# A change to a kernel

A Trainium2 kernel in raw Bass. Each change is traced through the code before it is run; then its result is given, and at the end why.

## The inputs

From the reference program:

~~~python
kernel_name = 'mk_gnn_preln_d4_gnn_r32_1c4498'
~~~

The reference program's inputs, by name, type and shape:

~~~text
x: float32 [3125, 256]
src: int32 [53125]
dst: int32 [53125]
edge_type_64: int32 [53125]
edge_weight: float32 [53125]
L0_gnn_weight: float32 [256, 256]
L0_gnn_attn_l: float32 [4, 64]
L0_gnn_attn_r: float32 [4, 64]
L1_gnn_W1: float32 [256, 256]
L1_gnn_b1: float32 [256]
L1_gnn_W2: float32 [256, 256]
L1_gnn_b2: float32 [256]
L2_gnn_query_emb: float32 [256]
L2_gnn_Wq: float32 [256, 256]
L2_gnn_bq: float32 [256]
L2_gnn_Wk: float32 [256, 256]
L2_gnn_bk: float32 [256]
L2_gnn_Wv: float32 [256, 256]
L2_gnn_bv: float32 [256]
L2_gnn_rel_w: float32 [64, 64]
L2_gnn_Wo: float32 [256, 256]
L2_gnn_bo: float32 [256]
L2_gnn_gamma: float32 [256]
L2_gnn_beta: float32 [256]
L3_gnn_W1: float32 [4, 256, 256]
L3_gnn_b1: float32 [4, 256]
L3_gnn_W2: float32 [4, 256, 64]
L3_gnn_b2: float32 [4, 64]
L3_gnn_A1: float32 [4, 129, 129]
L3_gnn_ab1: float32 [4, 129]
L3_gnn_A2: float32 [4, 129, 1]
L3_gnn_ab2: float32 [4, 1]
~~~

## The kernel

This version passes the check below. Parts that the changes do not touch are left out, as marked.

~~~python
from contextlib import ExitStack
import concourse.bass as bass
from concourse import mybir
ALU = mybir.AluOpType
ACT = mybir.ActivationFunctionType
AX = mybir.AxisListType
F32 = mybir.dt.float32
BF16 = mybir.dt.bfloat16
I32 = mybir.dt.int32
N = 3125
D = 256
E = 53125
H = 4
HD = 64
NB = 25
NR = 125
REL = 64
ATT = 2 * HD + 1
HA = H * ATT
EC = 416
ELAST = E - 127 * EC
NKEY = NB + 1
UT = 2
NU = (E + NB * (128 * UT - 1)) // (128 * UT)
RING = 4
AHEAD = 3
NT = UT * (NU + 1 + AHEAD)
NIT = NU // RING
# ... lines 29 to 36 left out
        self.eng, self.sem, self.n, self.i, self.per, self.inner = eng, sem, 0, None, 0, 0
# ... lines 38 to 46 left out
        self.i, self.per, self.inner = i, per, 0
# ... lines 48 to 50 left out
class Phase:
# ... lines 52 to 56 left out
    def sb(self, name, shape, dt=F32):
        return self.ctx.enter_context(self.nc.sbuf_tensor(f"{self.name}_{name}", shape, dt))
    def psum(self, name, shape, dt=F32):
        return self.ctx.enter_context(self.nc.psum_tensor(f"{self.name}_{name}", shape, dt))
    def sem(self, name):
        self.sems.append(self.nc.alloc_semaphore(f"{self.name}_{name}"))
        return self.sems[-1]
# ... lines 64 to 69 left out
def at(i, k, c):
    return i * k + c
# ... lines 72 to 92 left out
def wait_for(eng, sem, value):
    if not isinstance(value, int) or value > 0:
        eng.wait_ge(sem, value)
def stage_indices(act, index, slots, got, staged):
    def body(i):
        for k in range(RING):
            wait_for(act, got[k], at(i, 16 * UT, 0))
            act.copy(slots[:, k, :], index[:, bass.ds((i * RING + k) * UT, UT)]).then_inc(staged, 1)
    each_round(act, NIT, body)
def in_slots(i, k, ahead):
    return i * RING + (k + ahead), (k + ahead) % RING
def stage_ahead(act, index, slots, got, staged, i, k, ahead=AHEAD):
# ... lines 105 to 115 stand in the diff
                                        bass.IndirectOffsetOnAxis(ap=slots[:, k, j:j + 1], axis=0)).then_inc(got[k], 16)
    each_round(pool, NIT, body)
def turned_tile(ps, j):
    return tile_slot(ps, j)[:, 0:2 * NR].rearrange("p (k n) -> p k n", k=2)
def turn_and_multiply(pe, slots, ident, ps_turned, turned_slots, weights, ps_product, sems):
    filled, turned, turned_taken, multiplied, product_taken = sems
    nw = len(weights)
    for s in (turned, turned_taken):
        pe.sem_inc(s, TG)
    for s in (multiplied, product_taken):
        pe.sem_inc(s, TG * nw)
    with pe.Fori(0, NB // TG) as g:
# ... lines 128 to 134 left out
        for j in range(TG):
            pe.wait_ge(turned_taken, at(g, TG, TG + j + 1))
            for m in range(nw):
# ... lines 138 to 142 left out
                last.then_inc(multiplied, 1)
def feed_products(dve, fill, take, slots, ps_turned, turned_slots, ps_product, sems, nw=1):
    filled, turned, turned_taken, multiplied, product_taken = sems
    with dve.Fori(0, NB // TG) as g:
        for j in range(TG):
            dve.wait_ge(turned, at(g, TG, j + 1))
            fill(g * TG + j, slots[:, j, :]).then_inc(filled, 1)
        for j in range(TG):
            dve.wait_ge(turned, at(g, TG, TG + j + 1))
            dve.wait_ge(multiplied, at(g, TG * nw, (j + 1) * nw))
            dve.tensor_copy(turned_slots[:, j, :, :], turned_tile(ps_turned, j)).then_inc(turned_taken, 1)
        for p in range(TG * nw):
            dve.wait_ge(multiplied, at(g, TG * nw, TG * nw + p + 1))
            take(g * TG + p // nw, p % nw, tile_slot(ps_product, p)[0:NR, :]).then_inc(product_taken, 1)
# ... lines 157 to 166 stand in the diff
    rec_dst = nc.dram_tensor("rec_dst", (128 * NT, RW), F32).ap()
    top = ExitStack()
    with top:
        c = {}
        c["x"] = top.enter_context(nc.sbuf_tensor("x_nodes", [NR, NB, D], F32))
        c["iota"] = top.enter_context(nc.sbuf_tensor("iota", [128, 256], F32))
        c["row"] = top.enter_context(nc.sbuf_tensor("row", [128, 1], F32))
        c["ident"] = top.enter_context(nc.sbuf_tensor("ident", [128, 128], F32))
        c["bucket"] = top.enter_context(nc.sbuf_tensor("bucket", [128, 2, NU + AHEAD], I32))
        sort_edges_and_layer_0(nc, t, c, rec_src, rec_dst)
        c["record"] = top.enter_context(nc.sbuf_tensor("edge_records", [128, 2, NT, RW], F32))
# ... lines 178 to 186 left out
def sort_edges_and_layer_0(nc, t, c, rec_src, rec_dst):
    with Phase(nc, "sort") as phase:
        sb, sem = phase.sb, phase.sem
        iota, row, ident, bucket = c["iota"], c["row"], c["ident"], c["bucket"]
# ... lines 191 to 194 left out
        before = sb("before", [128, 128])
# ... lines 196 to 198 left out
        count = arena[:, NKEY * EC:2 * NKEY * EC].rearrange("p (b e) -> p b e", b=NKEY)
# ... lines 200 to 228 left out
        ps = phase.psum("ps_counts", [128, 512], F32)
# ... lines 230 to 234 left out
        dstep = sem("dstep")
# ... lines 236 to 244 left out
        turned = sem("turned")
        turned_taken = sem("turned_taken")
        multiplied = sem("multiplied")
# ... lines 248 to 253 left out
        staged = sem("staged")
# ... lines 255 to 452 left out
def layer_1(nc, t, c, rec_src, rec_dst):
    tab_h = nc.dram_tensor("tab_h", (N, D), F32).ap()
    x, iota, ident = c["x"], c["iota"], c["ident"]
    with Phase(nc, "l1") as phase:
        sb, sem = phase.sb, phase.sem
        h = sb("h", [NR, NB, D])
        square = sb("square", [NR, NB, D])
        acc = sb("acc", [NR, NB, D + 1])
# ... lines 461 to 464 left out
        slots = sb("slots", [NR, TG, D])
        turned_slots = sb("turned_slots", [128, TG, 2, NR])
        idx_slot = sb("idx_slot", [128, RING, UT], I32)
        rows = sb("rows", [128, RING, UT, D + 1])
        sel = sb("sel", [128, RING, UT, 128])
        ps = phase.psum("ps", [128, 8, 512], F32)
        ps_turned, ps_product, ps_sum = ps[:, 0:4], ps[:, 4:7], ps[:, 0:4]
        records_loaded, w_loaded, w_turned, w_ready = sem("records_loaded"), sem("w_loaded"), sem("w_turned"), sem("w_ready")
        dstep, var_ready, std_ready, h_ready, h_stored = (sem(n) for n in ("dstep", "var_ready", "std_ready", "h_ready", "h_stored"))
        others_ready = sem("others_ready")
        dense = [[sem(f"{n}{k}") for n in ("filled", "turned", "turned_taken", "multiplied", "product_taken")] for k in range(2)]
        staged, apart, sel_ready, summed, added = (sem(n) for n in ("staged", "apart", "sel_ready", "summed", "added"))
        got = [sem(f"got{k}") for k in range(RING)]
# ... lines 478 to 509 left out
            def body(i):
                for k in range(RING):
                    pe.wait_ge(sel_ready, at(i, RING, k + 1))
                    wait_for(pe, added, at(i, RING, k + 1 - RING))
                    pe.wait_ge(got[k], at(i, 16 * UT, 16 * UT))
                    for j in range(UT):
                        last = pe.matmul(ps_sum[0:NR, k, 0:D + 1], sel[:, k, j, 0:NR], rows[:, k, j, :],
                                         start=(j == 0), stop=(j == UT - 1))
                    last.then_inc(summed, 1)
# ... lines 519 to 522 left out
        def _(dve):
# ... lines 524 to 532 left out
            dve.sem_inc(h_ready, 1)
# ... lines 534 to 538 left out
            step(dve.tensor_tensor(x[:], x[:], bias[:, 0, :].unsqueeze(1).to_broadcast([NR, NB, D]), ALU.add))
            feed_products(dve, lambda b, slot: dve.tensor_copy(slot, h[:, b, :]), add_to_x, slots, ps_turned, turned_slots, ps_product, dense[0])
            def body(i):
                for k in range(RING):
                    wait_for(dve, summed, at(i, RING, k + 1 - RING))
# ... lines 544 to 551 stand in the diff
            step(dve.tensor_scalar(total, acc[:, :, D], 1.0, None, ALU.max))
            step(dve.reciprocal(total, total))
            step(dve.tensor_tensor(acc[:, :, 0:D], acc[:, :, 0:D], wide(total), ALU.mult))
            feed_products(dve, lambda b, slot: dve.tensor_copy(slot, acc[:, b, 0:D]), add_to_x, slots, ps_turned, turned_slots, ps_product, dense[1])
def layer_2(nc, t, c):
    with Phase(nc, "l2") as phase:
        sb = phase.sb
# ... lines 559 to 561 left out
        b["score"] = sb("score", [128, NT, H])
        b["top"] = sb("top", [NR, NB, H])
# ... lines 564 to 568 left out
def layer_2_scores(nc, t, c, b):
    x, iota, ident = c["x"], c["iota"], c["ident"]
    record, bucket = c["record"][:, 1], c["bucket"][:, 1]
    with Phase(nc, "l2a") as phase:
        sb, sem = phase.sb, phase.sem
        h, v, score = b["h"], b["v"], b["score"]
# ... lines 575 to 579 left out
        rel = sb("rel", [REL, HD])
        rel_wide = sb("rel_wide", [REL, H, HD])
        slots = sb("slots", [NR, TG, D])
        turned_slots = sb("turned_slots", [128, TG, 2, NR])
        idx_slot = sb("idx_slot", [128, RING, UT], I32)
# ... lines 585 to 591 stand in the diff
        nodes_ready, k_stored, others_ready = sem("nodes_ready"), sem("k_stored"), sem("others_ready")
# ... lines 593 to 599 stand in the diff
        def _(sp):
            for k, name in enumerate("qkv"):
                sp.dma_start(w[:, k], t[f"L2_gnn_W{name}"].rearrange("(k p) d -> p k d", p=128)).then_inc(w_loaded, 16)
# ... lines 603 to 609 left out
        def _(pool):
            pool.wait_ge(k_stored, 32)
            gather_rows(pool, b["tab_k"], idx_slot, lambda k, j: rows[:, k, j, :], got, staged, apart, keys_ready)
        @block.scalar
        def _(act):
            act.wait_ge(var_ready, 1)
            act.activation(stats[:, 2, :], stats[:, 1, :], ACT.Sqrt).then_inc(std_ready, 1)
# ... lines 617 to 631 stand in the diff
            pe.wait_ge(w_loaded, 128)
            turn_and_multiply(pe, slots, ident, ps_turned, turned_slots, [w[:, k] for k in range(3)], ps_product, dense)
            pe.wait_ge(nodes_ready, 1)
            def turn(i, k, ahead):
                u, slot = in_slots(i, k, ahead)
                pe.wait_ge(sel_ready, at(i, RING, k + ahead + 1))
                wait_for(pe, sel_turned_ready, at(i, RING, k + ahead - 1))
                for j in range(UT):
                    for half in range(2):
                        last = pe.transpose(ps[:, slot % 2, (2 * j + half) * 128:(2 * j + half + 1) * 128],
# ... lines 642 to 665 stand in the diff
            step = Steps(dve, dstep)
            dve.memset(sel[:], 0.0)
            step(dve.memset(score[:], 0.0))
# ... lines 669 to 677 left out
            feed_products(dve, lambda n, slot: dve.tensor_tensor(slot, h[:, n, :], bias[:, 3, :], ALU.add),
                          lambda n, m, product: dve.tensor_tensor(nodes[m][:, n, :], product, bias[:, m, :], ALU.add),
                          slots, ps_turned, turned_slots, ps_product, dense, nw=3)
            dve.sem_inc(nodes_ready, 1)
            def select(i, k, ahead):
                u, slot = in_slots(i, k, ahead)
                wait_for(dve, sel_turned_ps, at(i, RING, k + ahead + 1 - RING))
                for j in range(UT):
                    tile = u * UT + j
# ... lines 687 to 705 stand in the diff
    record, bucket = c["record"][:, 1], c["bucket"][:, 1]
    parts = 3 * UT * H
    with Phase(nc, "l2b") as phase:
        sb, sem = phase.sb, phase.sem
# ... lines 710 to 716 left out
        barred = sb("barred", [128, 2, UT, 128], BF16)
        piece_rows = sb("piece_rows", [parts, 2, 128], BF16)
        unit_top = sb("unit_top", [NR, 2, H])
# ... lines 720 to 727 stand in the diff
            def body(i):
                for k in range(RING):
                    act.wait_ge(turned, at(i, RING, k + 1))
                    wait_for(act, laid, at(i, RING, k - 1))
                    act.activation(barred[:, k % 2], ps_turned[:, k % 2, 0:UT * 128].rearrange("p (j n) -> p j n", j=UT),
                                   ACT.Identity, bias=negative[:, 0:1], scale=BIG)
                    act.copy(piece_rows[:, k % 2], ps_turned[0:parts, k % 2, UT * 128:(UT + 1) * 128]).then_inc(rows_ready, 1)
            each_round(act, NIT, body)
        @block.tensor
        def _(pe):
            def turn(i, k, ahead):
                u, slot = in_slots(i, k, ahead)
                pe.wait_ge(sel_ready, at(i, RING, k + ahead + 1))
                wait_for(pe, rows_ready, at(i, RING, k + ahead - 1))
                for j in range(UT):
                    pe.transpose(ps_turned[:, slot % 2, j * 128:(j + 1) * 128], sel[:, slot, j, :], ident_b[:])
                pe.transpose(ps_turned[0:parts, slot % 2, UT * 128:(UT + 1) * 128], piece_slot[:, slot, :], ident_b[:]).then_inc(turned, 1)
            def body(i):
# ... lines 746 to 752 stand in the diff
                                  start=True, stop=False)
                        for hd in range(H):
                            last = pe.matmul(bank[:, hd * 128:(hd + 1) * 128], pick[:, j * H + hd, :], piece_rows[:, k % 2],
                                             start=False, stop=(hd == H - 1))
                    last.then_inc(laid, 1)
            turn(0, 0, 0)
            each_round(pe, NIT, body)
        @block.vector
        def _(dve):
# ... lines 762 to 777 left out
            def select(i, k, ahead):
                u, slot = in_slots(i, k, ahead)
                wait_for(dve, turned, at(i, RING, k + ahead + 1 - RING))
                dve.tensor_copy(piece_slot[:, slot, :], pieces[:, bass.ds(u, 1)].rearrange("p o n k -> p (o n k)"))
# ... lines 782 to 801 stand in the diff
    record, bucket = c["record"][:, 1], c["bucket"][:, 1]
    with Phase(nc, "l2c") as phase:
        sb, sem = phase.sb, phase.sem
        h, v, score, top = b["h"], b["v"], b["score"], b["top"]
        acc = sb("acc", [NR, NB, D + H])
# ... lines 807 to 810 left out
        slots = sb("slots", [NR, TG, D])
        turned_slots = sb("turned_slots", [128, TG, 2, NR])
        idx_slot = sb("idx_slot", [128, RING, UT], I32)
        rows = sb("rows", [128, RING, UT, D])
        sel = sb("sel", [128, RING, UT, 128])
        sel_turned = sb("sel_turned", [128, 2, UT, 128])
        shifted = sb("shifted", [128, 2, UT, H])
        weighted = sb("weighted", [128, RING, UT, D + H])
        ps = phase.psum("ps", [128, 8, 512], F32)
        ps_turned, ps_product = ps[:, 0:4], ps[:, 4:7]
        w_loaded, dstep, var_ready, std_ready = (sem(n) for n in ("w_loaded", "dstep", "var_ready", "std_ready"))
        dense = [sem(n) for n in ("filled", "turned", "turned_taken", "multiplied", "product_taken")]
        staged, apart, sel_ready, sel_turned_ps, sel_turned_ready = (
            sem(n) for n in ("staged", "apart", "sel_ready", "sel_turned_ps", "sel_turned_ready"))
        top_rows, shifted_ready, exp_ready, weighted_ready, summed, added = (
            sem(n) for n in ("top_rows", "shifted_ready", "exp_ready", "weighted_ready", "summed", "added"))
        got = [sem(f"got{k}") for k in range(RING)]
# ... lines 828 to 837 left out
        def _(act):
            def take(i, k, ahead):
                u, slot = in_slots(i, k, ahead)
                act.wait_ge(sel_turned_ps, at(i, RING, k + ahead + 1))
                wait_for(act, top_rows, at(i, RING, k + ahead - 1))
                act.copy(sel_turned[:, slot % 2], ps[:, slot % 2, 0:UT * 128].rearrange("p (j n) -> p j n", j=UT)).then_inc(sel_turned_ready, 1)
            def exponentials(i, k, ahead):
                u, slot = in_slots(i, k, ahead)
                act.wait_ge(shifted_ready, at(i, RING, k + ahead + 1))
                wait_for(act, summed, at(i, RING, k + ahead + 1 - RING))
                act.activation(weighted[:, slot, :, D:D + H], shifted[:, slot % 2], ACT.Exp, scale=1.0 / HD ** 0.5).then_inc(exp_ready, 1)
# ... lines 849 to 860 stand in the diff
            act.activation(stats[:, 2, :], stats[:, 1, :], ACT.Sqrt).then_inc(std_ready, 1)
        @block.tensor
        def _(pe):
            def turn(i, k, ahead):
                u, slot = in_slots(i, k, ahead)
                pe.wait_ge(sel_ready, at(i, RING, k + ahead + 1))
                wait_for(pe, sel_turned_ready, at(i, RING, k + ahead - 1))
# ... lines 868 to 899 stand in the diff
        def _(dve):
            step = Steps(dve, dstep)
            step(dve.memset(acc[:], 0.0))
            def select(i, k, ahead):
                u, slot = in_slots(i, k, ahead)
                wait_for(dve, summed, at(i, RING, k + ahead + 1 - RING))
                for j in range(UT):
                    last = select_nodes(dve, sel[:, slot, j, :], iota, record, u * UT + j)
                last.then_inc(sel_ready, 1)
            def shift(i, k, ahead):
                u, slot = in_slots(i, k, ahead)
                dve.wait_ge(top_rows, at(i, RING, k + ahead + 1))
                wait_for(dve, exp_ready, at(i, RING, k + ahead - 1))
                dve.tensor_tensor(shifted[:, slot % 2], score[:, bass.ds(u * UT, UT), :],
                                  ps[:, 2 + slot % 2, 0:UT * H].rearrange("p (j h) -> p j h", j=UT), ALU.subtract).then_inc(shifted_ready, 1)
            def weigh(i, k):
                dve.wait_ge(exp_ready, at(i, RING, k + 1))
                wait_for(dve, summed, at(i, RING, k + 1 - RING))
                dve.wait_ge(got[k], at(i, 16 * UT, 16 * UT))
                for j in range(UT):
                    last = dve.tensor_tensor(weighted[:, k, j, 0:D].rearrange("p (h d) -> p h d", h=H),
                                             rows[:, k, j, :].rearrange("p (h d) -> p h d", h=H),
# ... lines 922 to 938 stand in the diff
            step(dve.tensor_tensor(total, total, empty[:], ALU.add))
            step(dve.reciprocal(total, total))
            for n in range(NB):
                rest = v[:, n, :].rearrange("p (h d) -> p h d", h=H)
                sums = acc[:, n, 0:D].rearrange("p (h d) -> p h d", h=H)
                dve.tensor_tensor(rest, rest, empty[:, n, :].unsqueeze(2).to_broadcast([NR, H, HD]), ALU.mult)
# ... lines 945 to 959 left out
def layer_3(nc, t, c):
    with ExitStack() as ctx:
        b = {}
        b["tab_dst"] = nc.dram_tensor("tab_dst", (N, HA), F32).ap()
        b["tab_feats"] = nc.dram_tensor("tab_feats", (N, D), F32).ap()
        b["score"] = ctx.enter_context(nc.sbuf_tensor("l3_score", [128, NT, H], F32))
        with nc.sbuf_tensor("l3_hid_src", [NR + 1, NB, HA], F32) as hid_src:
# ... lines 967 to 970 left out
def layer_3_nodes(nc, t, c, b):
    x, ident = c["x"], c["ident"]
    hid_src = b["hid_src"]
    with Phase(nc, "l3a") as phase:
        sb, sem = phase.sb, phase.sem
# ... lines 976 to 983 left out
        slots = sb("slots", [NR, TG, D])
# ... lines 985 to 989 left out
        ps = phase.psum("ps", [128, 8, 512], F32)
        PARTS = ((0, 3), (3, 5))
        w_loaded, dstep, var_ready, std_ready = (sem(n) for n in ("w_loaded", "dstep", "var_ready", "std_ready"))
        bias_turned, bias_ready = sem("bias_turned"), sem("bias_ready")
        filled, turned, turned_taken, hidden_ps, hidden_ready, feats_ps, feats_ready, node_ps, node_taken = (
            sem(n) for n in ("filled", "turned", "turned_taken", "hidden_ps", "hidden_ready", "feats_ps", "feats_ready",
                             "node_ps", "node_taken"))
        rows_ready, rows_stored, edge_row_loaded = sem("rows_ready"), sem("rows_stored"), sem("edge_row_loaded")
# ... lines 998 to 1033 left out
            def body(g):
                for hd in range(H):
                    act.wait_ge(hidden_ps, at(g, H, hd + 1))
                    wait_for(act, feats_ps, at(g, H, hd))
                    for m in range(2):
                        for s, (lo, hi) in enumerate(PARTS):
                            last = act.activation(hidden[:, m, lo:hi, :], ps[:, 2 * m + s, 0:(hi - lo) * NR].rearrange("p (j n) -> p j n", n=NR),
                                                  ACT.Relu, bias=b1[:, hd, m:m + 1])
                    last.then_inc(hidden_ready, 1)
                    take_feats(g, hd)
# ... lines 1044 to 1089 left out
        def _(dve):
# ... lines 1091 to 1101 left out
            def body(g):
# ... lines 1103 to 1123 left out
                dve.sem_inc(rows_ready, 1)
            each_round(dve, groups, body)
def layer_3_scores(nc, t, c, b):
    iota, ident = c["iota"], c["ident"]
    record, bucket = c["record"][:, 0], c["bucket"][:, 0]
    with Phase(nc, "l3b") as phase:
        sb, sem = phase.sb, phase.sem
        score, hid_src = b["score"], b["hid_src"]
        a2 = sb("a2", [128, HA])
        idx_slot = sb("idx_slot", [128, RING, UT], I32)
        rows = sb("rows", [128, RING, UT, HA])
        sel = sb("sel", [128, RING, UT, 128])
        sel_turned = sb("sel_turned", [128, 2, UT, 128])
        hid = sb("hid", [128, 2, UT, HA])
        dots = sb("dots", [128, 2, UT, H])
        ps = phase.psum("ps", [128, 6, 512], F32)
# ... lines 1140 to 1146 stand in the diff
        def _(sp):
# ... lines 1148 to 1154 stand in the diff
                u, slot = in_slots(i, k, ahead)
                act.wait_ge(sel_turned_ps, at(i, RING, k + ahead + 1))
                wait_for(act, src_ps, at(i, RING * UT, (k + ahead - 1) * UT))
                act.copy(sel_turned[:, slot % 2], ps[:, slot % 2, 0:UT * 128].rearrange("p (j n) -> p j n", j=UT)).then_inc(sel_turned_ready, 1)
            def body(i):
# ... lines 1160 to 1166 stand in the diff
                stage_ahead(act, c["other"][:, 0], idx_slot, got, staged, 0, u, 0)
            take(0, 0, 0)
            each_round(act, NIT, body)
        @block.tensor
        def _(pe):
            def turn(i, k, ahead):
                u, slot = in_slots(i, k, ahead)
                pe.wait_ge(sel_ready, at(i, RING, k + ahead + 1))
                wait_for(pe, sel_turned_ready, at(i, RING, k + ahead - 1))
                for j in range(UT):
# ... lines 1177 to 1191 stand in the diff
            turn(0, 0, 1)
            each_round(pe, NIT, body)
        @block.vector
        def _(dve):
            dve.memset(sel[:], 0.0)
            dve.memset(score[:], 0.0).then_inc(dstep, 1)
            dve.wait_ge(dstep, 1)
            dve.wait_ge(a2_loaded, 16)
            def select(i, k, ahead):
                u, slot = in_slots(i, k, ahead)
                wait_for(dve, sel_turned_ps, at(i, RING, k + ahead + 1 - RING))
                for j in range(UT):
                    select_nodes(dve, sel[:, slot, j, 0:NR], iota, record, u * UT + j)
                dve.tensor_copy(sel[:, slot, :, NR], record[:, bass.ds(u * UT, UT), 2]).then_inc(sel_ready, 1)
            def dot(i, k):
                slot = k % 2
                dve.wait_ge(relu_ready, at(i, RING, k + 1))
                for j in range(UT):
                    for hd in range(H):
# ... lines 1211 to 1238 stand in the diff
    record, bucket = c["record"][:, 0], c["bucket"][:, 0]
    with Phase(nc, "l3c") as phase:
        sb, sem = phase.sb, phase.sem
        score = b["score"]
        acc = sb("acc", [NR, NB, D + H])
        bias = sb("bias", [128, H])
        barred = sb("barred", [128, NT])
        top = sb("top", [128, 2, H])
        idx_slot = sb("idx_slot", [128, RING, UT], I32)
        rows = sb("rows", [128, RING, UT, D])
        sel = sb("sel", [128, RING, UT, 128])
        weighted = sb("weighted", [128, RING, UT, D + H])
        ps = phase.psum("ps", [128, RING, 512], F32)
        bias_loaded, dstep, top_ready, tops_ready, shifted_ready, exp_ready = (
            sem(n) for n in ("bias_loaded", "dstep", "top_ready", "tops_ready", "shifted_ready", "exp_ready"))
        staged, apart, sel_ready, weights_ready, weighted_ready, summed, added = (
            sem(n) for n in ("staged", "apart", "sel_ready", "weights_ready", "weighted_ready", "summed", "added"))
        got = [sem(f"got{k}") for k in range(RING)]
# ... lines 1257 to 1272 left out
            def body(i):
                for k in range(RING):
                    wait_for(act, summed, at(i, RING, k + 1 - RING))
                    act.copy(weighted[:, k, :, D:D + H], score[:, bass.ds((i * RING + k) * UT, UT), :]).then_inc(weights_ready, 1)
                    stage_ahead(act, c["other"][:, 0], idx_slot, got, staged, i, k)
# ... lines 1278 to 1280 left out
            def body(i):
                for k in range(RING):
                    pe.wait_ge(sel_ready, at(i, RING, k + 1))
                    pe.wait_ge(weighted_ready, at(i, RING, k + 1))
                    pe.wait_ge(weights_ready, at(i, RING, k + 1))
                    wait_for(pe, added, at(i, RING, k + 1 - RING))
                    for j in range(UT):
                        last = pe.matmul(ps[0:NR, k, 0:D + H], sel[:, k, j, 0:NR], weighted[:, k, j, :],
                                         start=(j == 0), stop=(j == UT - 1))
                    last.then_inc(summed, 1)
            each_round(pe, NIT, body)
        @block.vector
        def _(dve):
# ... lines 1294 to 1300 left out
            dve.tensor_reduce(top[:, 0, :], score[:].rearrange("p t h -> p h t"), AX.X, ALU.max).then_inc(top_ready, 1)
            dve.wait_ge(tops_ready, 1)
            dve.tensor_tensor(score[:], score[:], top[:, 1, :].unsqueeze(1).to_broadcast([128, NT, H]), ALU.subtract).then_inc(shifted_ready, 1)
            dve.wait_ge(exp_ready, 1)
            def select(i, k, ahead):
                u, slot = in_slots(i, k, ahead)
                wait_for(dve, summed, at(i, RING, k + ahead + 1 - RING))
                for j in range(UT):
# ... lines 1309 to 1314 stand in the diff
                    dve.wait_ge(got[k], at(i, 16 * UT, 16 * UT))
                    for j in range(UT):
                        last = dve.tensor_tensor(weighted[:, k, j, 0:D].rearrange("p (h d) -> p h d", h=H),
                                                 rows[:, k, j, :].rearrange("p (h d) -> p h d", h=H),
                                                 score[:, bass.ds((i * RING + k) * UT + j, 1), :].rearrange("p o h -> p (o h)")
# ... lines 1320 to 1330 stand in the diff
            step(dve.reciprocal(total, total))
            for n in range(NB):
                sums = acc[:, n, 0:D].rearrange("p (h d) -> p h d", h=H)
                last = dve.tensor_tensor(sums, sums, total[:, n, :].unsqueeze(2).to_broadcast([NR, H, HD]), ALU.mult)
# ... lines 1335 to 1355 left out
~~~

## The check

Each version is built for the chip and then run in the instruction-level simulator with its race detector on. The run must end, and the outputs must be finite and agree with the reference within bounds. A version can fail by a data race, a semaphore race, a deadlock, NaN or inf, wrong values, a read of memory that it has not written, or a refusal by the build. The simulator fills memory that was never written with NaN and refuses most reads of bytes that still belong to an earlier tile. The race detector takes semaphore waits and drains, with what follows from them, as order. Queue order serves between TensorE's matmuls and transposes, except in the row-tile case below; on another engine it does not order a compute instruction's write after an earlier compute instruction's read, whatever the distance. It also counts as data races, when nothing orders them, two engines on one PSUM bank and 32-partition quadrant, reads included; two matmuls from different row tiles of one tiling mode into one bank and quadrant; and two Pool instructions in which different Q7 cores both read or both write the same 16 partitions, the cores being counted from each operand's start partition. A wait on an engine's compute instruction covers its earlier compute instructions. Most reads of SBUF or PSUM bytes last written under another tensor's name are refused, padding included.

## Change 1, to the kernel above

~~~diff
--- before.py
+++ after.py
@@ -105,11 +105,11 @@
     u, slot = in_slots(i, k, ahead)
     wait_for(act, got[slot], at(i, 16 * UT, (k + ahead) // RING * 16 * UT))
     act.copy(slots[:, slot, :], index[:, bass.ds(u * UT, UT)]).then_inc(staged, 1)
-def gather_rows(pool, table, slots, rows, got, staged, apart, freed):
+def gather_rows(pool, table, slots, rows, got, staged, apart, freed, per=1):
     def body(i):
         for k in range(RING):
             pool.wait_ge(staged, at(i, RING, k + 1))
-            wait_for(pool, freed, at(i, RING, k + 1 - RING))
+            wait_for(pool, freed, at(i, RING * per, (k + 1 - RING) * per))
             pool.sem_inc(apart, 1)
             for j in range(UT):
                 pool.indirect_dma_start(rows(k, j), None, table,
@@ -157,10 +157,16 @@
     dve.wait_ge(product_taken, (NB + TG) * nw)
 def select_nodes(dve, out, iota, record, tile):
     return dve.tensor_scalar(out, iota[:, 0:out.shape[1]], record[:, bass.ds(tile, 1), 1], None, ALU.is_equal)
-def add_unit(dve, i, k, acc, sums, bucket, summed, added):
+def load_buckets(nc, engine, bucket, first, count=RING):
+    return nc.values_load_multi_w_load_instructions(bucket[0:1, bass.ds(first, count)], engines=(engine,),
+                                                    min_val=0, max_val=NB - 1)[1]
+def load_buckets_before(nc, engine, bucket, i):
+    if isinstance(i, int) and i == 0:
+        return (None,) + tuple(load_buckets(nc, engine, bucket, 0, RING - 1))
+    return load_buckets(nc, engine, bucket, i * RING - 1)
+def add_unit(dve, i, k, acc, sums, b, summed, added):
     dve.wait_ge(summed, at(i, RING, k + 1))
     wait_for(dve, added, at(i, RING, k))
-    b = dve.value_load(bucket[0:1, bass.ds(i * RING + k, 1)], min_val=0, max_val=NB - 1)
     dve.tensor_tensor(acc[:, bass.ds(b, 1), :], acc[:, bass.ds(b, 1), :], sums.unsqueeze(1), ALU.add).then_inc(added, 1)
 def make_program(nc, t, out, upto=4):
     rec_src = nc.dram_tensor("rec_src", (128 * NT, RW), F32).ap()
@@ -544,8 +550,9 @@
                     for j in range(UT):
                         last = select_nodes(dve, sel[:, k, j, 0:NR], iota, c["record"][:, 0], (i * RING + k) * UT + j)
                     last.then_inc(sel_ready, 1)
-                for k in range(RING):
-                    add_unit(dve, i, k, acc, ps_sum[0:NR, k, 0:D + 1], c["bucket"][:, 0], summed, added)
+                buckets = load_buckets(nc, mybir.EngineType.DVE, c["bucket"][:, 0], i * RING)
+                for k in range(RING):
+                    add_unit(dve, i, k, acc, ps_sum[0:NR, k, 0:D + 1], buckets[k], summed, added)
             each_round(dve, NIT, body)
             dve.wait_ge(added, NU)
             total = stats[:, 0, :]
@@ -585,7 +592,7 @@
         rows = sb("rows", [128, RING, UT, D])
         sel = sb("sel", [128, RING, UT, 256])
         sel_turned = sb("sel_turned", [128, 2, UT, 256])
-        q_rows = sb("q_rows", [128, 2, UT, D])
+        keys = sb("keys", [128, 2, UT, D])
         ps = phase.psum("ps", [128, 8, 512], F32)
         ps_turned, ps_product = ps[:, 0:4], ps[:, 4:7]
         w_loaded, dstep, var_ready, std_ready = (sem(n) for n in ("w_loaded", "dstep", "var_ready", "std_ready"))
@@ -593,7 +600,7 @@
         dense = [sem(n) for n in ("filled", "turned", "turned_taken", "multiplied", "product_taken")]
         staged, apart, sel_ready, sel_turned_ps, sel_turned_ready = (
             sem(n) for n in ("staged", "apart", "sel_ready", "sel_turned_ps", "sel_turned_ready"))
-        keys_ready, q_ready, multiplied, scored = (sem(n) for n in ("keys_ready", "q_ready", "e_multiplied", "scored"))
+        rows_ps, keys_ready, products_ready, scored = (sem(n) for n in ("rows_ps", "keys_ready", "products_ready", "scored"))
         got = [sem(f"got{k}") for k in range(RING)]
         block = phase.ctx.enter_context(nc.Block())
         @block.sync
@@ -617,15 +624,16 @@
             act.wait_ge(others_ready, 1)
             for u in range(AHEAD):
                 stage_ahead(act, c["other"][:, 1], idx_slot, got, staged, 0, u, 0)
+            def take(i, k, ahead):
+                u, slot = in_slots(i, k, ahead)
+                act.wait_ge(sel_turned_ps, at(i, RING, k + ahead + 1))
+                wait_for(act, rows_ps, at(i, RING, k + ahead - 1))
+                act.copy(sel_turned[:, slot % 2], ps[:, slot % 2].rearrange("p (j n) -> p j n", j=UT)).then_inc(sel_turned_ready, 1)
             def body(i):
                 for k in range(RING):
                     stage_ahead(act, c["other"][:, 1], idx_slot, got, staged, i, k)
-                    act.wait_ge(sel_turned_ps, at(i, RING, k + 1))
-                    wait_for(act, multiplied, at(i, RING, k - 1))
-                    act.copy(sel_turned[:, k % 2], ps[:, k % 2].rearrange("p (j n) -> p j n", j=UT)).then_inc(sel_turned_ready, 1)
-                    act.wait_ge(multiplied, at(i, RING, k + 1))
-                    wait_for(act, scored, at(i, RING, k - 1))
-                    act.copy(q_rows[:, k % 2], ps[:, 2 + k % 2].rearrange("p (j d) -> p j d", j=UT)).then_inc(q_ready, 1)
+                    take(i, k, 1)
+            take(0, 0, 0)
             each_round(act, NIT, body)
         @block.tensor
         def _(pe):
@@ -642,24 +650,20 @@
                                             sel[:, slot, j, half * 128:(half + 1) * 128], ident[:])
                 last.then_inc(sel_turned_ps, 1)
             def body(i):
-                for k in range(RING):
-                    turn(i, k, 1)
-                    wait_for(pe, scored, at(i, RING, k - 1))
-                    pe.wait_ge(got[k], at(i, 16 * UT, 16 * UT))
+                buckets = load_buckets(nc, mybir.EngineType.PE, bucket, i * RING)
+                for k in range(RING):
+                    turn(i, k, 2)
                     pe.wait_ge(sel_turned_ready, at(i, RING, k + 1))
+                    wait_for(pe, products_ready, at(i, RING, k - 1))
                     for j in range(UT):
-                        keys = ps[:, 4 + k % 2, j * D:(j + 1) * D]
-                        pe.matmul(keys, ident[:], rows[:, k, j, :], start=True, stop=False)
-                        last = pe.matmul(keys, sel_turned[0:REL, k % 2, j, 128:256],
-                                         rel_wide[:].rearrange("r h d -> r (h d)"), start=False, stop=True)
-                    last.then_inc(keys_ready, 1)
-                    wait_for(pe, q_ready, at(i, RING, k - 1))
-                    node_tile = pe.value_load(bucket[0:1, bass.ds(i * RING + k, 1)], min_val=0, max_val=NB - 1)
+                        pe.matmul(ps[:, 4 + k % 2, j * D:(j + 1) * D], sel_turned[0:REL, k % 2, j, 128:256],
+                                  rel_wide[:].rearrange("r h d -> r (h d)"), start=True, stop=True)
                     for j in range(UT):
                         last = pe.matmul(ps[:, 2 + k % 2, j * D:(j + 1) * D], sel_turned[0:NR, k % 2, j, 0:128],
-                                         q[:, bass.ds(node_tile, 1), :].rearrange("p o d -> p (o d)"), start=True, stop=True)
-                    last.then_inc(multiplied, 1)
+                                         q[:, bass.ds(buckets[k], 1), :].rearrange("p o d -> p (o d)"), start=True, stop=True)
+                    last.then_inc(rows_ps, 1)
             turn(0, 0, 0)
+            turn(0, 0, 1)
             each_round(pe, NIT, body)
         @block.vector
         def _(dve):
@@ -687,19 +691,27 @@
                     dve.tensor_scalar(sel[:, slot, j, 0:NR], iota[:, 0:NR], record[:, bass.ds(tile, 1), 1], None, ALU.is_equal)
                     last = dve.tensor_scalar(sel[:, slot, j, 128:128 + REL], iota[:, 0:REL], record[:, bass.ds(tile, 1), 2], None, ALU.is_equal)
                 last.then_inc(sel_ready, 1)
-            def body(i):
-                for k in range(RING):
-                    select(i, k, 2)
+            def reduce(i, k):
+                dve.wait_ge(products_ready, at(i, RING, k + 1))
+                dve.tensor_reduce(score[:, bass.ds((i * RING + k) * UT, UT), :],
+                                  keys[:, k % 2].rearrange("p j (h d) -> p (j h) d", h=H), AX.X, ALU.add).then_inc(scored, 1)
+            def body(i):
+                for k in range(RING):
+                    dve.wait_ge(rows_ps, at(i, RING, k + 1))
+                    dve.wait_ge(got[k], at(i, 16 * UT, 16 * UT))
+                    wait_for(dve, scored, at(i, RING, k - 1))
+                    dve.tensor_tensor(keys[:, k % 2], rows[:, k], ps[:, 4 + k % 2].rearrange("p (j d) -> p j d", j=UT),
+                                      ALU.add).then_inc(keys_ready, 1)
+                    if k or not isinstance(i, int):
+                        reduce(i, k - 1)
                     dve.wait_ge(keys_ready, at(i, RING, k + 1))
-                    dve.wait_ge(q_ready, at(i, RING, k + 1))
-                    keys = ps[:, 4 + k % 2].rearrange("p (j d) -> p j d", j=UT)
-                    dve.tensor_tensor(q_rows[:, k % 2], q_rows[:, k % 2], keys, ALU.mult).then_inc(dstep, 1)
-                    dve.wait_ge(dstep, at(i, RING, step.n + k + 1))
-                    dve.tensor_reduce(score[:, bass.ds((i * RING + k) * UT, UT), :],
-                                      q_rows[:, k % 2].rearrange("p j (h d) -> p (j h) d", h=H), AX.X, ALU.add).then_inc(scored, 1)
-            select(0, 0, 0)
-            select(0, 1, 0)
+                    dve.tensor_tensor(keys[:, k % 2], keys[:, k % 2], ps[:, 2 + k % 2].rearrange("p (j d) -> p j d", j=UT),
+                                      ALU.mult).then_inc(products_ready, 1)
+                    select(i, k, 3)
+            for u in range(3):
+                select(0, 0, u)
             each_round(dve, NIT, body)
+            reduce(NIT, -1)
             dve.wait_ge(scored, NU)
 def layer_2_top(nc, c, b):
     iota, row, ident, score, top = c["iota"], c["row"], c["ident"], b["score"], b["top"]
@@ -720,8 +732,8 @@
         negative = sb("negative", [128, 1])
         ps = phase.psum("ps", [128, 4, 512], F32)
         ps_turned = phase.psum("ps_turned", [128, 2, 1024], BF16)
-        dstep, sel_ready, turned, rows_ready, laid, topped = (
-            sem(n) for n in ("dstep", "sel_ready", "turned", "rows_ready", "laid", "topped"))
+        dstep, sel_ready, turned, rows_ready, laid, reduced, topped = (
+            sem(n) for n in ("dstep", "sel_ready", "turned", "rows_ready", "laid", "reduced", "topped"))
         block = phase.ctx.enter_context(nc.Block())
         @block.scalar
         def _(act):
@@ -746,7 +758,7 @@
                 for k in range(RING):
                     turn(i, k, 1)
                     pe.wait_ge(rows_ready, at(i, RING, k + 1))
-                    wait_for(pe, topped, at(i, RING, k - 1))
+                    wait_for(pe, reduced, at(i, RING, k - 1))
                     for j in range(UT):
                         bank = ps[:, 2 * (k % 2) + j]
                         pe.matmul(bank, ident_b[:], barred[:, k % 2, j, :].unsqueeze(1).to_broadcast([128, H, 128]),
@@ -782,20 +794,26 @@
                 for j in range(UT):
                     last = select_nodes(dve, sel[:, slot, j, :], iota, record, u * UT + j)
                 last.then_inc(sel_ready, 1)
-            def body(i):
-                for k in range(RING):
-                    select(i, k, 2)
+            def merge(i, k, n):
+                dve.wait_ge(reduced, at(i, RING, k + 1))
+                wait_for(dve, topped, at(i, RING, k))
+                dve.tensor_tensor(top[:, bass.ds(n, 1), :], top[:, bass.ds(n, 1), :], unit_top[:, k % 2, :].unsqueeze(1),
+                                  ALU.max).then_inc(topped, 1)
+            def body(i):
+                buckets = load_buckets_before(nc, mybir.EngineType.DVE, bucket, i)
+                for k in range(RING):
                     dve.wait_ge(laid, at(i, RING, k + 1))
+                    wait_for(dve, topped, at(i, RING, k - 1))
                     dve.tensor_reduce(unit_top[:, k % 2, :], ps[0:NR, 2 * (k % 2):2 * (k % 2) + 2, :].rearrange(
-                        "p j (h e) -> p h j e", h=H), AX.XY, ALU.max).then_inc(dstep, 1)
-                    dve.wait_ge(dstep, at(i, RING, step.n + k + 1))
-                    wait_for(dve, topped, at(i, RING, k))
-                    n = dve.value_load(bucket[0:1, bass.ds(i * RING + k, 1)], min_val=0, max_val=NB - 1)
-                    dve.tensor_tensor(top[:, bass.ds(n, 1), :], top[:, bass.ds(n, 1), :], unit_top[:, k % 2, :].unsqueeze(1),
-                                      ALU.max).then_inc(topped, 1)
-            select(0, 0, 0)
-            select(0, 1, 0)
+                        "p j (h e) -> p h j e", h=H), AX.XY, ALU.max).then_inc(reduced, 1)
+                    if k or not isinstance(i, int):
+                        merge(i, k - 1, buckets[k])
+                    select(i, k, 3)
+            for u in range(3):
+                select(0, 0, u)
             each_round(dve, NIT, body)
+            last_bucket, = load_buckets(nc, mybir.EngineType.DVE, bucket, NU - 1, 1)
+            merge(NIT, -1, last_bucket)
             dve.wait_ge(topped, NU)
 def layer_2_values(nc, t, c, b):
     x, iota, ident = c["x"], c["iota"], c["ident"]
@@ -849,12 +867,12 @@
             def body(i):
                 for k in range(RING):
                     stage_ahead(act, c["other"][:, 1], idx_slot, got, staged, i, k)
-                    take(i, k, 2)
                     exponentials(i, k, 1)
+                    take(i, k, 3)
             for u in range(AHEAD):
                 stage_ahead(act, c["other"][:, 1], idx_slot, got, staged, 0, u, 0)
-            take(0, 0, 0)
-            take(0, 0, 1)
+            for u in range(3):
+                take(0, 0, u)
             exponentials(0, 0, 0)
             each_round(act, NIT, body)
             act.wait_ge(var_ready, 1)
@@ -868,32 +886,35 @@
                 for j in range(UT):
                     last = pe.transpose(ps[:, slot % 2, j * 128:(j + 1) * 128], sel[:, slot, j, :], ident[:])
                 last.then_inc(sel_turned_ps, 1)
-            def tops(i, k, ahead):
+            def tops(i, k, ahead, n):
                 u, slot = in_slots(i, k, ahead)
                 pe.wait_ge(sel_turned_ready, at(i, RING, k + ahead + 1))
                 wait_for(pe, shifted_ready, at(i, RING, k + ahead - 1))
-                n = pe.value_load(bucket[0:1, bass.ds(u, 1)], min_val=0, max_val=NB - 1)
                 for j in range(UT):
                     last = pe.matmul(ps[:, 2 + slot % 2, j * H:(j + 1) * H], sel_turned[0:NR, slot % 2, j, :],
                                      top[:, bass.ds(n, 1), :].rearrange("p o h -> p (o h)"), start=True, stop=True)
                 last.then_inc(top_rows, 1)
             def body(i):
-                for k in range(RING):
-                    turn(i, k, 2)
-                    tops(i, k, 1)
+                buckets = load_buckets(nc, mybir.EngineType.PE, bucket, i * RING + 2)
+                for k in range(RING):
+                    tops(i, k, 2, buckets[k])
                     pe.wait_ge(weighted_ready, at(i, RING, k + 1))
                     wait_for(pe, added, at(i, RING, k + 1 - RING))
                     for j in range(UT):
                         last = pe.matmul(ps[0:NR, 4 + k, 0:D + H], sel[:, k, j, 0:NR], weighted[:, k, j, :],
                                          start=(j == 0), stop=(j == UT - 1))
                     last.then_inc(summed, 1)
+                    turn(i, k, 3)
+            first_buckets = load_buckets(nc, mybir.EngineType.PE, bucket, 0, 2)
             turn(0, 0, 0)
             turn(0, 0, 1)
-            tops(0, 0, 0)
+            tops(0, 0, 0, first_buckets[0])
+            turn(0, 0, 2)
+            tops(0, 0, 1, first_buckets[1])
             each_round(pe, NIT, body)
             pe.wait_ge(w_loaded, 64)
             pe.wait_ge(added, NU)
-            pe.wait_ge(sel_turned_ready, NU + 2)
+            pe.wait_ge(sel_turned_ready, NU + 3)
             pe.wait_ge(shifted_ready, NU + 1)
             turn_and_multiply(pe, slots, ident, ps_turned, turned_slots, [wo], ps_product, dense)
         @block.vector
@@ -922,17 +943,19 @@
                                              weighted[:, k, j, D:D + H].unsqueeze(2).to_broadcast([128, H, HD]), ALU.mult)
                 last.then_inc(weighted_ready, 1)
             def body(i):
-                for k in range(RING):
+                buckets = load_buckets_before(nc, mybir.EngineType.DVE, bucket, i)
+                for k in range(RING):
+                    weigh(i, k)
+                    shift(i, k, 1)
+                    if k or not isinstance(i, int):
+                        add_unit(dve, i, k - 1, acc, ps[0:NR, 4 + (k - 1) % RING, 0:D + H], buckets[k], summed, added)
                     select(i, k, 3)
-                    shift(i, k, 1)
-                    weigh(i, k)
-                    if k or not isinstance(i, int):
-                        add_unit(dve, i, k - 1, acc, ps[0:NR, 4 + (k - 1) % RING, 0:D + H], bucket, summed, added)
             for u in range(3):
                 select(0, 0, u)
             shift(0, 0, 0)
             each_round(dve, NIT, body)
-            add_unit(dve, NIT, -1, acc, ps[0:NR, 4 + RING - 1, 0:D + H], bucket, summed, added)
+            last_bucket, = load_buckets(nc, mybir.EngineType.DVE, bucket, NU - 1, 1)
+            add_unit(dve, NIT, -1, acc, ps[0:NR, 4 + RING - 1, 0:D + H], last_bucket, summed, added)
             dve.wait_ge(added, NU)
             total = acc[:, :, D:D + H]
             step(dve.tensor_scalar(empty[:], total, 0.0, None, ALU.is_equal))
@@ -1140,7 +1163,7 @@
         a2_loaded, dstep, staged, apart, sel_ready, sel_turned_ps, sel_turned_ready = (
             sem(n) for n in ("a2_loaded", "dstep", "staged", "apart", "sel_ready", "sel_turned_ps", "sel_turned_ready"))
         src_ps, hid_ready, relu_ready, scored = (sem(n) for n in ("src_ps", "hid_ready", "relu_ready", "scored"))
-        hid_units = sem("hid_units")
+        dotted = sem("dotted")
         got = [sem(f"got{k}") for k in range(RING)]
         block = phase.ctx.enter_context(nc.Block())
         @block.sync
@@ -1148,7 +1171,7 @@
             sp.dma_start(a2[:], bcast_rows(t["L3_gnn_A2"].rearrange("h a o -> (h a o)"), 128)).then_inc(a2_loaded, 16)
         @block.gpsimd
         def _(pool):
-            gather_rows(pool, b["tab_dst"], idx_slot, lambda k, j: rows[:, k, j, :], got, staged, apart, hid_units)
+            gather_rows(pool, b["tab_dst"], idx_slot, lambda k, j: rows[:, k, j, :], got, staged, apart, hid_ready, per=UT)
         @block.scalar
         def _(act):
             def take(i, k, ahead):
@@ -1160,7 +1183,7 @@
                 for k in range(RING):
                     stage_ahead(act, c["other"][:, 0], idx_slot, got, staged, i, k)
                     take(i, k, 1)
-                    act.wait_ge(hid_units, at(i, RING, k + 1))
+                    act.wait_ge(hid_ready, at(i, RING * UT, (k + 1) * UT))
                     flat = hid[:, k % 2].rearrange("p j a -> p (j a)")
                     act.activation(flat, flat, ACT.Relu).then_inc(relu_ready, 1)
             for u in range(AHEAD):
@@ -1177,15 +1200,15 @@
                     last = pe.transpose(ps[:, slot % 2, j * 128:(j + 1) * 128], sel[:, slot, j, :], ident[:])
                 last.then_inc(sel_turned_ps, 1)
             def body(i):
+                buckets = load_buckets(nc, mybir.EngineType.PE, bucket, i * RING)
                 for k in range(RING):
                     turn(i, k, 2)
                     pe.wait_ge(sel_turned_ready, at(i, RING, k + 1))
-                    n = pe.value_load(bucket[0:1, bass.ds(i * RING + k, 1)], min_val=0, max_val=NB - 1)
                     for j in range(UT):
                         wait_for(pe, hid_ready, at(i, RING * UT, (k - 1) * UT + j + 1))
                         for half in range(2):
                             last = pe.matmul(ps[:, 2 + 2 * j + half, 0:HA // 2], sel_turned[0:NR + 1, k % 2, j, :],
-                                             hid_src[:, bass.ds(n, 1), half * (HA // 2):(half + 1) * (HA // 2)].rearrange("p o a -> p (o a)"),
+                                             hid_src[:, bass.ds(buckets[k], 1), half * (HA // 2):(half + 1) * (HA // 2)].rearrange("p o a -> p (o a)"),
                                              start=True, stop=True)
                         last.then_inc(src_ps, 1)
             turn(0, 0, 0)
@@ -1211,28 +1234,32 @@
                         cols = slice(hd * ATT, (hd + 1) * ATT)
                         last = dve.tensor_tensor_reduce(hid[:, slot, j, cols], hid[:, slot, j, cols], a2[:, cols], 1.0, 0.0,
                                                         ALU.mult, ALU.add, dots[:, slot, j, hd:hd + 1])
-                last.then_inc(dstep, 1)
-                dve.wait_ge(dstep, at(i, RING, k + 2))
-                dve.tensor_copy(score[:, bass.ds((i * RING + k) * UT, UT), :], dots[:, slot]).then_inc(scored, 1)
-            def body(i):
-                for k in range(RING):
-                    select(i, k, 3)
+                last.then_inc(dotted, 1)
+            def keep(i, k):
+                dve.wait_ge(dotted, at(i, RING, k + 1))
+                dve.tensor_copy(score[:, bass.ds((i * RING + k) * UT, UT), :], dots[:, k % 2]).then_inc(scored, 1)
+            def body(i):
+                for k in range(RING):
                     dve.wait_ge(got[k], at(i, 16 * UT, 16 * UT))
-                    wait_for(dve, scored, at(i, RING, k - 1))
+                    wait_for(dve, dotted, at(i, RING, k - 1))
                     for j in range(UT):
                         dve.wait_ge(src_ps, at(i, RING * UT, k * UT + j + 1))
                         last = dve.tensor_tensor(hid[:, k % 2, j, :].rearrange("p (s a) -> p s a", s=2),
                                                  rows[:, k, j, :].rearrange("p (s a) -> p s a", s=2),
                                                  ps[:, 2 + 2 * j:4 + 2 * j, 0:HA // 2], ALU.add)
                         last.then_inc(hid_ready, 1)
-                    dve.wait_ge(hid_ready, at(i, RING * UT, (k + 1) * UT))
-                    dve.sem_inc(hid_units, 1)
+                    select(i, k, 3)
+                    if k > 1 or not isinstance(i, int):
+                        keep(i, k - 2)
                     if k or not isinstance(i, int):
+                        wait_for(dve, scored, at(i, RING, k - 2))
                         dot(i, k - 1)
             for u in range(3):
                 select(0, 0, u)
             each_round(dve, NIT, body)
+            keep(NIT, -2)
             dot(NIT, -1)
+            keep(NIT, -1)
             dve.wait_ge(scored, NU)
 def layer_3_pool(nc, t, c, b):
     x, iota = c["x"], c["iota"]
@@ -1309,6 +1336,7 @@
                     last = select_nodes(dve, sel[:, slot, j, 0:NR], iota, record, u * UT + j)
                 last.then_inc(sel_ready, 1)
             def body(i):
+                buckets = load_buckets_before(nc, mybir.EngineType.DVE, bucket, i)
                 for k in range(RING):
                     select(i, k, 2)
                     wait_for(dve, summed, at(i, RING, k + 1 - RING))
@@ -1320,11 +1348,12 @@
                                                  .unsqueeze(2).to_broadcast([128, H, HD]), ALU.mult)
                     last.then_inc(weighted_ready, 1)
                     if k or not isinstance(i, int):
-                        add_unit(dve, i, k - 1, acc, ps[0:NR, (k - 1) % RING, 0:D + H], bucket, summed, added)
+                        add_unit(dve, i, k - 1, acc, ps[0:NR, (k - 1) % RING, 0:D + H], buckets[k], summed, added)
             select(0, 0, 0)
             select(0, 0, 1)
             each_round(dve, NIT, body)
-            add_unit(dve, NIT, -1, acc, ps[0:NR, RING - 1, 0:D + H], bucket, summed, added)
+            last_bucket, = load_buckets(nc, mybir.EngineType.DVE, bucket, NU - 1, 1)
+            add_unit(dve, NIT, -1, acc, ps[0:NR, RING - 1, 0:D + H], last_bucket, summed, added)
             dve.wait_ge(added, NU)
             total = acc[:, :, D:D + H]
             step(dve.tensor_scalar(total, total, 1e-10, None, ALU.add))
~~~

### Trace

1. Hunks in order.
- `gather_rows`: new `per`, scaling the `freed` wait.
- `load_buckets`, `load_buckets_before`: new register loads of 4, 3 or 1 entries; `add_unit` takes `b` ready made.
- Layer 1: four buckets loaded per round.
- l2a: `q_rows` becomes `keys`; semaphores `rows_ps`, `keys_ready`, `products_ready`, `scored`; banks 0-1 turned, 2-3 q, 4-5 rel. ACT turns one ahead, PE two, DVE three; the reduce is deferred one unit.
- l2b: new `reduced`; merge deferred by one; select 3 ahead.
- l2c: take 3, tops 2, turn 3 ahead; the final wait becomes NU+3.
- l3b: `hid_units` removed, `dotted` added, score copy deferred by two.
- l3c: buckets loaded per round.

2. Constants: NU = (53125+25*255)//256 = 59500//256 = 232, NIT = 58, NT = 2*(232+4) = 472 tiles, so records hold units 0 to 235. Bucket entries run 0 to 234.

3. Does each `buckets[k]` name the right unit? Direct form: i*4+k, which is unit k. Before-form, i=0: `(None,)+` entries 0,1,2, so `buckets[k]` is unit k-1, and k=0 is skipped by `if k or not isinstance(i, int)`. At i=5: first = 19, so `buckets[0]` is unit 19, which is 5*4-1. Tail: `NU - 1` = 231, for `add_unit(NIT, -1)`, also 231. l2c PE: first = i*4+2 for `tops(i, k, 2, ...)`; at i=57 this reads 230 to 233, below 235. Entry 233 is new (232 was read before). The lines that fill the buckets are left out; the tensor is declared with NU+AHEAD entries, and nothing printed shows 233 differing. The builder function's body and its register use are not printed either.

4. l2a, PE side. Body k: `turn(i,k,2)` writes bank k%2 and waits `sel_turned_ready` at k+1, so unit k has been copied out. Rel and q matmuls write banks 4+k%2 and 2+k%2 after `products_ready` k-1, so unit k-2's multiply is done, and its earlier add from bank 4 too. Does removing `got[k]` from PE matter? PE no longer reads `rows`; DVE now waits `got[k]` before its add. The identity matmul is gone, so rel uses start=True, stop=True: each j writes its own 256 columns, and clearing bits does not touch j=0's data.

5. l2a, ACT. `take(i,k,1)` copies unit k+1 into slot (k+1)%2 after `rows_ps` k, so unit k-1's matmuls have read that slot. `rows_ps` sits on the last q matmul; the rel matmuls come earlier on PE and complete in order.

6. l2a, DVE. k=0: rows_ps>=1, got[0]>=32, add into keys[0], wait keys_ready 1, multiply, select unit 3. k=1: add into keys[1]; `reduce(0)` waits products_ready 1; multiply. k=2: add into keys[0] waits scored>=1, which is reduce(0). Middle i=5,k=0: unit 20 waits scored>=19, units 0 to 18 reduced; reduce(5,-1) waits products_ready>=20 and reads keys[(-1)%2] = keys[1], unit 19. The tail reduces 231 and waits scored 232. Each add or multiply has one PSUM input. The pool frees rows by `keys_ready` k-3, the add that read unit k-4's rows.

7. Can l2a hang? `select(i,k,3)` waits sel_turned_ps>=k, unit k-1's turn, already made for rows_ps. PE at k=1 turns unit 3, needing sel_ready 4 from DVE's k=0, which needs rows_ps 1 and got[0]>=32. PE's k=0 needs three selects, all in the prologue. PE's prologue turns 0 and 1 use different banks. ACT's prologue take(0) precedes PE's need for sel_turned_ready 1. The chain closes. PE's last turn is unit 233 and DVE selects up to 234, inside 236 record units.

8. l2b. Reduce k writes unit_top[k%2] after topped>=k-1, merge k-2 done. Merge k-1 waits reduced>=k and topped>=k-1. PE reuses banks 2*(k%2)+j after reduced>=k-1, so the bank reader of k-2 is done. Select k+3 waits turned>=k for both `sel` and `piece_slot`. Does `pieces[:, bass.ds(u, 1)]` reach unit 234? Its shape is left out; it was indexed to 233 before. `score` has 236 units, and the verdict cannot rest on the unseen size. It remains a risk. Tail merge uses entry 231 with unit_top[1], unit 231's slot.

9. l2c, buffers. `take(k+3)` writes sel_turned[(k+1)%2] after top_rows>=k+2, the tops of unit k+1. `turn(k+3)` writes bank (k+1)%2 after sel_turned_ready>=k+2, the copy of k+1. `tops(k+2)` writes bank 2+k%2 after shifted_ready>=k+1, unit k's shift. `shift(k+1)` writes shifted[(k+1)%2] after exp_ready>=k. `select(k+3)` needs summed>=k, which covers both uses of unit k-1's `sel`: the turn was earlier on PE. `weigh` and `exponentials` keep their summed waits.

10. l2c, progress. Prologue: PE turn 0, turn 1, tops 0 (sel_turned_ready 1), turn 2 (sel_turned_ready 1), tops 1 (sel_turned_ready 2). ACT takes 0, 1, then 2 after top_rows 1 and sel_turned_ps 3. DVE shifts 0, ACT exponentiates 0. PE k=0: tops 2 needs sel_turned_ready 3 and shifted 1, both available; then matmul 0 after weigh(0); then turn 3 after select(3). DVE's k=0: weigh 0, shift 1 (top_rows 2, made), select 3. ACT's k=0: exponential 1, then take 3 after turn 3. Steady k: weigh(k) needs exponential k from ACT body k-1, whose shift(k) is in DVE body k-1. No circular wait. With `take` after `exponentials`, ACT never blocks unit k+1's exponent on turn k+3.

11. l2c, end. Takes total 3+232 = 235 = NU+3, matching the PE wait; shifts total 233 = NU+1. The dense part thus starts after ACT's last PSUM read, DVE's last shift, and added 232 for banks 4-7.

12. l3b, gather. Wait is (k-3)*2 of `hid_ready`: both adds of unit k-4, the readers of rows. ACT waits 2(k+1), replacing the unit counter exactly. Dropping DVE's own `hid_ready` wait leaves dot(k-1) reading the other slot, after relu_ready. Overwriting hid[k%2] waits dotted>=k-1, dot(k-2), itself after its relu.

13. l3b, `dots`. keep(k-2) waits dotted>=k-1. dot(k-1) overwrites keep(k-3)'s slot after scored>=k-2. In the tail, is dot(231) ordered after keep(229), both on dots[1]? No `scored` wait precedes it, but keep(230) waits dotted>=231, dot 230's completion, and keep(229) was issued before dot 230 on DVE; a wait on an engine's compute instruction covers its earlier compute instructions. That orders it. The final keep waits dotted 232 and scored ends at 232. For i=0, keep starts at k=2 with unit 0, so none is skipped.

14. l3b progress: PE's turn of unit k+2 needs select from DVE body k-1, which follows the adds of k-1, needing src_ps and `got` of k-1 and dotted>=k-2. With three prologue selects this starts. ACT's take(k+1) waits src_ps 2k before its hid wait, with no cycle.

15. Layer 1 and l3c: each add still waits `added` for the previous unit, so repeated buckets remain ordered. l3c's buckets[k] match unit k-1, as in step 3.

16. Space: `keys` has the shape of `q_rows`; only one semaphore is added, in l2b. The SBUF and PSUM footprint of the printed lines does not change.

17. Weighing: no ordering, count or slot fault was found. The riskiest new access is the tail dot into `dots[1]`, closed by keep(230)'s `dve.wait_ge(dotted, ...)`. What remains is unseen: the extent of `pieces`, bucket 233, and register use with four live buckets. The forecast is that it should pass.

Verdict before the run: it passes the check (chance of passing: 82 in 100).

### Result

The version passed the check.

## Why change 1 passed

A near version failed with a data race:

~~~text
RaceCondition: Single-core race (core 0)
WRITE(l2b_unit_top) without proper synchronization with prior op READ(l2b_unit_top) which is DVE instruction #2874, but this WRITE is only synchronized with DVE instructions through #2872.
Prior Instruction I-3430 : DVE TensorTensor out=[dt.float32@l2_top_set:R[DVE_tmp_3435][[100, 125], [1, 4]]] in=[dt.float32@l2_top_set:R[DVE_tmp_3435][[100, 125], [1, 4]], dt.float32@l2b_unit_top_set:[[8, 125], [1, 4]]] op=AluOpType.max  update:S[l2b_topped]++1
[cut]
~~~

From that version to this one:

~~~diff
--- before.py
+++ after.py
@@ -804,4 +804,5 @@
                 for k in range(RING):
                     dve.wait_ge(laid, at(i, RING, k + 1))
+                    wait_for(dve, topped, at(i, RING, k - 1))
                     dve.tensor_reduce(unit_top[:, k % 2, :], ps[0:NR, 2 * (k % 2):2 * (k % 2) + 2, :].rearrange(
                         "p j (h e) -> p h j e", h=H), AX.XY, ALU.max).then_inc(reduced, 1)
~~~

The easiest place to break is `unit_top` in layer_2_top. It has two slots, and reduce k overwrites the slot that merge k-2 reads. Before the change, merge k followed reduce k in the same trip. The `wait_for(dve, topped, at(i, RING, k))` before merge k-1 therefore proved merge k-2 complete before reduce k was issued.

The change moves merge k-1 behind reduce k, so that wait now comes too late. `laid` does not help, since PE's waits before it, on `reduced` at k-1 and on `sel_ready` at k+2, reach only DVE instructions issued before merge k-2. The added `wait_for(dve, topped, at(i, RING, k - 1))` before the reduce restores the order: topped at k-1 means merges 0 to k-2 are done.

The near version lacks only that line. Its message names a write to `l2b_unit_top` against the read by DVE #2874, the max into `l2_top_set` that updates `l2b_topped`, which is a merge. Order reached only #2872. The writer is not printed, but is likely the reduce two units later.

The deciding rule comes from the check's statement: on an engine other than TensorE, queue order does not order a compute instruction's write after an earlier compute instruction's read. The Trainium skill's VectorE page calls DRAIN a start-to-start gap and not a data-visibility fence, but its measured cases are reads after writes. Whether this overwrite goes wrong on a chip is not run.

The trace in hindsight. The forecast was right. Step 8 decided it: reduce k waits for topped of at least k-1, so merge k-2 has finished reading the slot. It did not notice that the moved merge took the old protection with it.

One count in step 1 is incomplete: it gives register loads of 4, 3 or 1 entries, but `first_buckets` in l2c loads 2. Nothing in the verdict rests on it.

Steps 3 and 8 left open the bucket fill, the extent of `pieces` at unit 234, and register use by the buckets. The pass settles these for the build and the check's inputs: entry 233 and unit 234 caused no refusal, and the live buckets were accepted.

To carry over. When a consumer on VectorE is deferred by one unit behind the next producer, recheck each two-slot buffer between them: the wait that used to prove the older read complete may now be issued after the overwrite.
